# A change to a kernel

A Trainium2 kernel in raw Bass. Each change is traced through the code before it is run; then its result is given, and at the end why.

## The inputs

From the reference program:

~~~python
kernel_name = 'mk_recurrent_d1_jaxref_r4_c70a21'
~~~

The reference program's inputs, by name, type and shape:

~~~text
L0_attn_x: float32 [4, 1024, 256]
L0_attn_W_q: float32 [256, 256]
L0_attn_W_k: float32 [256, 256]
L0_attn_W_v: float32 [256, 256]
L0_attn_W_o: float32 [256, 256]
L0_ffn_wqkv: float32 [2, 256, 1536]
L0_ffn_q_scale: float32 [2, 64]
L0_ffn_k_scale: float32 [2, 64]
L0_ffn_wo: float32 [2, 512, 256]
L0_ffn_ln_g: float32 [2, 256]
L0_ffn_ln_b: float32 [2, 256]
L0_ffn_w1: float32 [2, 256, 1364]
L0_ffn_b1: float32 [2, 1364]
L0_ffn_w2: float32 [2, 682, 256]
L0_ffn_b2: float32 [2, 256]
~~~

## The kernel

This version passes the check below. Parts that the changes do not touch are left out, as marked.

~~~python
import numpy as np
import concourse.bass as bass
from concourse import mybir
from contextlib import ExitStack
F32 = mybir.dt.float32
F32R = mybir.dt.float32r
BF16 = mybir.dt.bfloat16
ALU = mybir.AluOpType
ACT = mybir.ActivationFunctionType
AX = mybir.AxisListType
P = 128
D = 256
KD = D // P
BATCH, SEQ = 4, 1024
TOK = BATCH * SEQ
TILES = TOK // P
TPB = SEQ // P
# ... lines 18 to 20 left out
CH, CD = 16, 16
GH = 4
CG = CH // GH
CS = CD ** -0.5
VW = 32
PAIRS = [(0, 0), (0, 1), (0, 2), (1, 0), (1, 1), (2, 0)]
SHIFT_ROW = len(PAIRS) * CD
SROWS = SHIFT_ROW + 2
LAYERS = 2
LH, LD = 8, 64
# ... lines 31 to 36 left out
ONE = 1
# ... lines 38 to 45 left out
def phase_project(nc, K, x, X, QKP, VA, wqk, wv):
    with ExitStack() as c:
        sb = lambda n, s, d: c.enter_context(nc.sbuf_tensor(n, s, d))
        ps = lambda n, s, d: c.enter_context(nc.psum_tensor(n, s, d))
        mine = []
        def sem(name):
            mine.append(c.enter_context(nc.semaphore(name)))
            return mine[-1]
# ... lines 54 to 70 left out
        w_loaded, w_hi, w_split = sem("p1_w_loaded"), sem("p1_w_hi"), sem("p1_w_split")
        x_loaded = [sem(f"p1_x_loaded{i}") for i in range(2)]
        stats = sem("p1_stats")
        mv_ready, ve_ready, rstd_ready = sem("p1_mv_ready"), sem("p1_ve_ready"), sem("p1_rstd_ready")
        xn_ready = sem("p1_xn_ready")
        xn_stored = [sem(f"p1_xn_stored{i}") for i in range(2)]
        t_ready, t_hi, t_lo = sem("p1_t_ready"), sem("p1_t_hi"), sem("p1_t_lo")
        q_ready, part0, rest_ready, part1, part2 = (
            sem("p1_q_ready"), sem("p1_part0"), sem("p1_rest_ready"), sem("p1_part1"), sem("p1_part2"))
        part_stored = [sem(f"p1_part_stored{i}") for i in range(2)]
        v_ready, v_copied, v_preset = sem("p1_v_ready"), sem("p1_v_copied"), sem("p1_v_preset")
        v_stored = [sem(f"p1_v_stored{i}") for i in range(2)]
# ... lines 83 to 93 left out
        def _(sp):
# ... lines 95 to 103 left out
            def rest_of(s, j, it):
# ... lines 105 to 108 left out
                sp.wait_ge(v_copied, ONE + 2 + s * 2 + 2)
                sp.dma_start(va_t[s], vaug[:, j].rearrange("p n h w -> p n (h w)")).then_inc(v_stored[j], 16)
            def step(s, j, it, final):
                store_xn(s, j, it)
                if not final and not (isinstance(s, int) and s >= SUPERS - 2):
                    sp.dma_start(xin[:, j], x_t[s + 2]).then_inc(x_loaded[j], 16)
                rest_of(s, j, it)
# ... lines 116 to 121 left out
        def _(pool):
            pool.memset(vaug[:, :, :, :, CD + 1:VW], 0.0).then_inc(v_preset, 1)
            pool.memset(vaug[:, :, :, :, CD:CD + 1], 1.0).then_inc(v_preset, 1)
            pool.sem_inc(part2, 2)
            def rstd_of(s, j):
                pool.wait_ge(mv_ready, ONE + (s + 1) * SUP)
                pool.sem_inc(K.passed, 1)
# ... lines 129 to 131 left out
            def step(s, j, it, final):
                if not final:
                    rstd_of(s + 1, 1 - j)
                for g in range(CG):
                    pool.wait_ge(part1, ONE + s * CG + g + 1)
                    pool.tensor_tensor(parts[:, g % 2, 2], rest[:, g % 2], parts[:, g % 2, 1],
                                       ALU.subtract).then_inc(part2, 1)
            steps(pool, lambda: rstd_of(0, 0), step, None)
        @block.scalar
        def _(act):
            act.wait_ge(w_loaded, ONE + 32)
            act.activation(whi[:, :, :], wst[:, :, :], ACT.Copy).then_inc(w_hi, 1)
            def hi_of(s, j):
                act.wait_ge(t_ready, ONE + s + 1)
                act.activation(thi[:, j], pT[:, :, :], ACT.Copy).then_inc(t_hi, 1)
            def step(s, j, it, final):
                if not final:
                    hi_of(s + 1, 1 - j)
                for g in range(CG):
                    u = s * CG + g
                    act.wait_ge(q_ready, ONE + u + 1)
                    act.wait_ge(part_stored[g % 2], ONE + (s * (CG // 2) + g // 2) * 16)
                    act.activation(parts[:, g % 2, 0], pQ[:, g], ACT.Copy).then_inc(part0, 1)
                    act.wait_ge(rest_ready, ONE + CG + u + 1)
                    act.activation(parts[:, g % 2, 1], rest[:, g % 2], ACT.Copy).then_inc(part1, 1)
            steps(act, lambda: hi_of(0, 0), step, None)
        @block.vector
        def _(dve):
# ... lines 160 to 163 left out
            dve.sem_inc(rest_ready, CG)
            dve.sem_inc(v_copied, 2)
            def normalise(s, j, it):
# ... lines 167 to 170 left out
                dve.sem_inc(K.passed, 1)
# ... lines 172 to 185 left out
            def step(s, j, it, final):
# ... lines 187 to 195 left out
                for v in range(2):
                    dve.wait_ge(v_ready, ONE + s * 2 + v + 1)
                    if v == 0:
                        dve.wait_ge(v_stored[j], ONE + it * 16)
                    dve.tensor_copy(vaug[:, j, 2 * v:2 * v + 2, :, 0:CD],
                                    pV[:, v].rearrange("p n (h w) -> p n h w", w=CD)).then_inc(v_copied, 1)
            steps(dve, first, step, None)
        @block.tensor
        def _(pe):
# ... lines 205 to 214 left out
            def step(s, j, it, final):
# ... lines 216 to 218 left out
                for g in range(CG):
# ... lines 220 to 222 left out
                    for i, (w, t, k) in enumerate(terms):
                        ins = pe.matmul(pQ[:, g], w[:, k, ws], t[:, j, k], start=i == 0, stop=i == len(terms) - 1)
                    ins.then_inc(q_ready, 1)
                for n in range(SUP):
                    v, o = n // 2, n % 2
                    if o == 0:
                        pe.wait_ge(v_copied, ONE + s * 2 + v + 1)
                    ts = slice(n * P, (n + 1) * P)
                    terms = [(t, w, k) for k in range(KD) for t, w in ((thi, whi), (thi, wlo), (tlo, whi))]
                    for i, (t, w, k) in enumerate(terms):
                        ins = pe.matmul(pV[:, v, o], t[:, j, k, ts], w[:, k, 512:768], start=i == 0, stop=i == len(terms) - 1)
                    if o == 1:
                        ins.then_inc(v_ready, 1)
            steps(pe, first, step, None)
def phase_causal(nc, K, QKP, VA, AO):
    ITERS = BATCH * CG
# ... lines 239 to 251 stand in the diff
        return q0, (half + 1) * HALF - q0
    with ExitStack() as c:
        sb = lambda n, s, d: c.enter_context(nc.sbuf_tensor(n, s, d))
        ps = lambda n, s, d: c.enter_context(nc.psum_tensor(n, s, d))
        mine = []
# ... lines 257 to 265 stand in the diff
        nm = sb("ca_nm", [P, TPB, GH], F32)
        nms = sb("ca_nms", [P, TPB, 2, GH], BF16)
        shift = sb("ca_shift", [2 * GH, SEQ], BF16)
        pr = sb("ca_pr", [P, 2, 2, 2, 512], F32)
        ot = sb("ca_ot", [P, 2, 512], F32)
        rec = sb("ca_rec", [P, 2, SUP, GH], F32)
        att = sb("ca_att", [P, 2, SUP, GH, CD], F32)
        pS = ps("ca_pS", [P, 2, 2, 512], F32)
# ... lines 274 to 281 stand in the diff
        ot_copied, rec_done = sem("ca_ot_copied"), sem("ca_rec_done")
        att_stored = [sem(f"ca_att_stored{i}") for i in range(2)]
        va_t = VA.rearrange("(b t p) (g c) -> b g p t c", b=BATCH, p=P, g=CG)
        ao_t = AO.rearrange("(b f t p) (g c) -> b f g p t c", b=BATCH, f=2, p=P, g=CG)
        LOADS = 2 * len(PAIRS) + 1
# ... lines 287 to 297 stand in the diff
            pool.wait_ge(made, ONE + 1)
            pool.memset(mask_q[:, :], 0.0).then_inc(made, 1)
            pool.memset(mask_k[:, :], 0.0).then_inc(made, 1)
            pool.memset(mx[:, :, :, :], BIG).then_inc(made, 1)
# ... lines 302 to 307 left out
        def _(sp):
            def load(n, u):
                b, g = n // CG, n % CG
                for r, (a, k) in enumerate(PAIRS):
                    rows = slice(r * CD, (r + 1) * CD)
                    src = QKP[n].rearrange("(z h d) c s -> z c d h s", z=2, h=GH)
                    sp.dma_start(qs[rows, u], src[0, a]).then_inc(loaded[u], 16)
                    sp.dma_start(ks[rows, u], src[1, k]).then_inc(loaded[u], 16)
                sp.dma_start(va[:, u], va_t[b, g]).then_inc(loaded[u], 16)
            def place_shift(u, jobs):
                sp.wait_ge(ring_free, ONE + RING + jobs)
                for part in range(2):
                    for h in range(GH):
                        sp.dma_start(qs[SHIFT_ROW + part:SHIFT_ROW + part + 1, u, h, :],
                                     shift[part * GH + h:part * GH + h + 1, :]).then_inc(shifted[u], 16)
            def store(n, half, jobs):
                sp.wait_ge(ring_free, ONE + RING + jobs)
                sp.dma_start(ao_t[n // CG, half, n % CG], att[:, half].rearrange("p t h d -> p t (h d)"))\
# ... lines 326 to 344 stand in the diff
        def _(pe):
            def ring(job, n):
                pe.wait_ge(ring_free, ONE + n * RJ + job + 1)
                return pR[job % RING]
            def maxima(idx, n, u, job):
                h, i, ch = MAXJOBS[idx]
                k0 = ch * 512
                w = min((i + 1) * P - k0, 512)
                bank = ring(*job)
                diag = k0 + w == (i + 1) * P
                ins = pe.matmul(bank[:, 0:w], qs[0:SHIFT_ROW, u, h, i * P:(i + 1) * P],
                                ks[0:SHIFT_ROW, u, h, k0:k0 + w], start=True, stop=not diag)
                if diag:
                    ins = pe.matmul(bank[:, w - P:w], K.identb[:, :], mask_q[:, :], start=False, stop=True)
                ins.then_inc(ring_full, 1)
            def turn_shift(n, job):
                pe.wait_ge(split_done, ONE + n + 1)
                view = ring(*job)[0:2 * GH, :].bitcast(BF16)
                for i in range(TPB):
                    ins = pe.transpose(view[:, i * P:(i + 1) * P], nms[:, i].rearrange("p a h -> p (a h)"),
                                       K.identb[:, :])
                ins.then_inc(ring_full, 1)
            def scores(n, u, k):
                half, j = STEPS[k]
                q0, w = span(k)
                for pair in range(2):
                    pe.wait_ge(p_ready, ONE + n * 2 * NSTEP + 2 * k + pair + 1)
# ... lines 372 to 379 left out
            def weighted(n, u, k):
                half, j = STEPS[k]
                q0, w = span(k)
                o = q0 - half * HALF
                pe.wait_ge(p_ready, ONE + 2 + n * 2 * NSTEP + 2 * k + 2)
                if j == 0:
                    pe.wait_ge(ot_copied, ONE + n * 2 + half)
                last = j == (half + 1) * (TPB // 2) - 1
                for h in range(GH):
                    ins = pe.matmul(pO[h * VW:(h + 1) * VW, o:o + w], va[:, u, j, h * VW:(h + 1) * VW],
                                    pr[:, k % 2, h // 2, h % 2, 0:w], start=j == 0, stop=last)
                ins.then_inc(pv_done, 1)
            def turn_out(n, half, job):
                pe.wait_ge(ot_copied, ONE + n * 2 + half + 1)
                bank = ring(*job)
                for t in range(SUP):
                    ins = pe.transpose(bank[:, t * P:(t + 1) * P], ot[:, half, t * P:(t + 1) * P], K.ident[:, :])
                ins.then_inc(ring_full, 1)
            def first():
                pe.wait_ge(loaded[0], ONE + LOADS * 16)
# ... lines 400 to 433 stand in the diff
                        act.wait_ge(s_ready, ONE + n * 2 * NSTEP + 2 * k + pair + 1)
# ... lines 435 to 448 stand in the diff
            def take_max(idx, job):
                h, i, ch = MAXJOBS[idx]
                w = min((i + 1) * P - ch * 512, 512)
                jb, n = job
                dve.wait_ge(ring_full, ONE + n * RJ + jb + 1)
                dve.tensor_reduce(mx[:, i, h, ch:ch + 1], pR[jb % RING][:, 0:w], AX.X, ALU.max,
                                  negate=True).then_inc(ring_free, 1)
            def split(n, jobs_before):
                dve.wait_ge(ring_free, ONE + RING + jobs_before)
                dve.tensor_tensor(nm[:, :, :], mx[:, :, :, 0], mx[:, :, :, 1], ALU.min).then_inc(min_done, 1)
                dve.wait_ge(min_done, ONE + n + 1)
                dve.tensor_copy(nms[:, :, 0], nm[:, :, :]).then_inc(hi_done, 1)
                dve.wait_ge(hi_done, ONE + n + 1)
                dve.tensor_tensor(nms[:, :, 1], nm[:, :, :], nms[:, :, 0], ALU.subtract).then_inc(split_done, 1)
            def take_shift(job):
                jb, m = job
                dve.wait_ge(ring_full, ONE + m * RJ + jb + 1)
                dve.tensor_copy(shift[:, :], pR[jb % RING][0:2 * GH, :].bitcast(BF16)).then_inc(ring_free, 1)
            def take_out(n, half, job):
                jb, m = job
                dve.wait_ge(ring_full, ONE + m * RJ + jb + 1)
                v = pR[jb % RING][:, :].rearrange("p (t h c) -> p t h c", t=SUP, h=GH)
                dve.reciprocal(rec[:, half], v[:, :, :, CD]).then_inc(rec_done, 1)
                dve.wait_ge(rec_done, ONE + n * 2 + half + 1)
                dve.wait_ge(att_stored[half], ONE + n * 16)
                dve.tensor_tensor(att[:, half], v[:, :, :, 0:CD],
                                  rec[:, half, :, :, None].broadcast_to([P, SUP, GH, CD]),
                                  ALU.mult).then_inc(ring_free, 1)
            def first():
                for idx in range(NJ):
# ... lines 479 to 506 stand in the diff
     tc, tsn, rr, qkn, v, kt, qz, nmax, sums, rsum, pe_, pn, pt, oth, otl, x1, pX, pS) = W.tensors
    qkv_st, qkv_hi, qkv_lo = W.weights
    base, masks = K.base, K.masks
    S = W.sems
    g0 = layer * NW
    def steps(e, step):
        with e.Fori(0, NW // 4 - 1) as it:
# ... lines 514 to 517 left out
    def ahead(w, j, it, n):
        if isinstance(w, int) and w + n >= NW:
            return None
        return w + n, (j + n) % 4, it + (j + n) // 4
    with nc.Block() as block:
        @block.sync
        def _(sp):
            sp.dma_start(qkv_st[:, :, :], wqkv[layer].rearrange("(k p) n -> p k n", p=P)).then_inc(S["w_loaded"], 16)
            sp.dma_start(wo_st[:, :, :], wo[layer].rearrange("(k p) n -> p k n", p=P)).then_inc(S["w_loaded"], 16)
            for i, src in enumerate((q_scale, k_scale)):
                for r in range(2):
                    row = src[layer]
                    for hf in range(2):
                        o = (hf ^ r) * (LD // 2)
                        sp.dma_start(scales[:, 2 * i + r, hf * (LD // 2):(hf + 1) * (LD // 2)],
                                     row[o:o + LD // 2][None, :].broadcast_to([P, LD // 2])).then_inc(S["w_loaded"], 16)
            def load(w, j, it):
                r0 = stage_row(2 * layer, w)
                sp.dma_start(xt[:, j], X[bass.ds(r0, P), :]).then_inc(S["x_loaded"][j], 16)
                sp.dma_start(hs[:, j], X[bass.ds(r0 - 1, P), P:D]).then_inc(S["x_loaded"][j], 16)
            for w in range(4):
                load(w, w, 0)
            def step(w, j, it):
                sp.wait_ge(S["x1_ready"], ONE + 2 + g0 + w + 1)
                sp.dma_start(X[bass.ds(stage_row(2 * layer + 1, w), P), :], x1[:, j % 2])\
                  .then_inc(S["x1_stored"][j % 2], 16)
                nxt = ahead(w, j, it, 4)
                if nxt:
                    load(*nxt)
# ... lines 547 to 549 left out
            sp.sem_inc(K.passed, 1)
        @block.gpsimd
        def _(pool):
            def squares(w, j, it):
                pool.wait_ge(S["k_copied"], ONE + g0 + w + 1)
                pool.wait_ge(S["ss_ready"], ONE + g0 + w)
                pool.tensor_tensor(sq[:, :], qk[:, j % 2], qk[:, j % 2], ALU.mult).then_inc(S["sq_ready"], 1)
            def rotated(w, j, it):
                pool.wait_ge(S["added"], ONE + g0 + w)
                t = w % TPB
                for z in range(2):
                    src = qk[:, j % 2, z * INNER:(z + 1) * INNER].rearrange("p (h f d) -> p h f d", f=2, d=LD // 2)
                    dst = tsn[:, z * INNER:(z + 1) * INNER].rearrange("p (h f d) -> p h f d", f=2, d=LD // 2)
                    s = tab[:, t, 2 * z + 1].rearrange("p (f d) -> p f d", f=2)[:, None].broadcast_to([P, LH, 2, LD // 2])
                    pool.tensor_tensor(dst, src[:, :, ::-1, :], s, ALU.mult).then_inc(S["ts_ready"], 1)
                pool.wait_ge(S["ss_ready"], ONE + g0 + w + 1)
                pool.sem_inc(K.passed, 1)
# ... lines 567 to 579 stand in the diff
                    rotated(*nxt)
            pool.memset(qz[:, :, :], 0.0).then_inc(S["cleared"], 1)
            pool.memset(kt[:, :, 1], 0.0).then_inc(S["cleared"], 1)
            pool.memset(v[:, 3], 0.0).then_inc(S["cleared"], 1)
            pool.wait_ge(S["tab_ready"], ONE + layer + 1)
# ... lines 585 to 591 stand in the diff
        def _(act):
            act.wait_ge(S["w_loaded"], ONE + (layer + 1) * 10 * 16)
            act.activation(qkv_hi[:, :, :], qkv_st[:, :, :], ACT.Copy).then_inc(S["w_hi"], 1)
            act.activation(wo_hi[:, :, :], wo_st[:, :, :], ACT.Copy).then_inc(S["w_hi"], 1)
            def turned(w, j, it):
                act.wait_ge(S["t_ready"], ONE + g0 + w + 1)
                act.activation(thi[:, j % 2], pX[:, 0, 0:D].rearrange("p (k t) -> p k t", k=KD), ACT.Copy)\
                   .then_inc(S["t_hi"], 1)
            def copy_q(w, j, it):
                act.wait_ge(S["q_ready"], ONE + g0 + w + 1)
                act.activation(qk[:, j % 2, 0:INNER], pX[:, 1], ACT.Copy).then_inc(S["q_copied"], 1)
            def copy_k(w, j, it):
                act.wait_ge(S["k_ready"], ONE + g0 + w + 1)
                act.activation(qk[:, j % 2, INNER:2 * INNER], pX[:, 2], ACT.Copy).then_inc(S["k_copied"], 1)
            def exps(w, j, it, hf):
                act.wait_ge(S["max_ready"], ONE + 2 * (g0 + w) + hf + 1)
                for h in range(4 * hf, 4 * hf + 4):
                    ins = act.activation(pe_[:, h], pS[:, h // 2, h % 2], ACT.Exp, bias=nmax[:, h:h + 1],
                                         accum_out=sums[:, h:h + 1])
                ins.then_inc(S["exp_done"], 1)
            def copy_p(w, j, it, ch):
                act.wait_ge(S["pt_ready"], ONE + 4 * (g0 + w) + ch + 1)
                act.activation(pt[:, ch], pX[:, (0, 1, 3, 0)[ch]], ACT.Copy).then_inc(S["pt_even"], 1)
            def copy_kt(w, j, it):
# ... lines 616 to 626 stand in the diff
                a1 = ahead(w, j, it, 1)
                a3 = ahead(w, j, it, 3)
                exps(w, j, it, 0)
                if a2:
                    copy_q(*a2)
# ... lines 632 to 643 stand in the diff
        @block.vector
        def _(dve):
            dve.wait_ge(S["w_hi"], ONE + 2 * layer + 2)
            dve.tensor_tensor(qkv_lo[:, :, :], qkv_st[:, :, :], qkv_hi[:, :, :].bitcast(F32), ALU.subtract)\
               .then_inc(S["w_split"], 1)
            dve.tensor_tensor(wo_lo[:, :, :], wo_st[:, :, :], wo_hi[:, :, :].bitcast(F32), ALU.subtract)\
               .then_inc(S["w_split"], 1)
            dve.tensor_tensor(tab[:, :, :, :].rearrange("p t f d -> p t (f d)"),
                              base[:, :, :, :].rearrange("p t f d -> p t (f d)"),
                              scales[:, :, :].rearrange("p f d -> p (f d)")[:, None, :].broadcast_to([P, TPB, 4 * LD]),
                              ALU.mult).then_inc(S["tab_ready"], 1)
            def lo_of(w, j, it):
# ... lines 656 to 664 stand in the diff
                t = w % TPB
                c = tab[:, t].rearrange("p (z f) d -> p z f d", z=2)[:, :, 0][:, :, None, :].broadcast_to([P, 2, LH, LD])
                dve.tensor_tensor(tc[:, :].rearrange("p (z h d) -> p z h d", z=2, h=LH),
                                  qk[:, j % 2].rearrange("p (z h d) -> p z h d", z=2, h=LH), c, ALU.mult)\
                   .then_inc(S["tc_ready"], 1)
            def sum_squares(w, j, it):
                dve.wait_ge(S["sq_ready"], ONE + g0 + w + 1)
                dve.wait_ge(S["ssc_ready"], ONE + g0 + w)
                dve.tensor_reduce(ss[:, j % 2], sq[:, :].rearrange("p (h d) -> p h d", d=LD), AX.X, ALU.add)\
# ... lines 674 to 678 left out
                dve.tensor_tensor(rr[:, :], tc[:, :], tsn[:, :], ALU.add).then_inc(S["added"], 1)
            def unit(w, j, it):
                dve.wait_ge(S["added"], ONE + g0 + w + 1)
                dve.wait_ge(S["rs_ready"], ONE + g0 + w + 1)
                dve.tensor_tensor(qkn[:, :].rearrange("p (h d) -> p h d", d=LD),
# ... lines 684 to 703 stand in the diff
            def lo_out(w, j, it):
                dve.wait_ge(S["ot_hi"], ONE + g0 + w + 1)
                dve.tensor_tensor(otl[:, :], pX[:, 2], oth[:, :].bitcast(F32), ALU.subtract).then_inc(S["ot_lo"], 1)
            def residual(w, j, it):
                dve.wait_ge(S["wo_ready"], ONE + g0 + w + 1)
                dve.wait_ge(S["x1_stored"][j % 2], ONE + (layer * (NW // 2) + (w // 2)) * 16)
                dve.tensor_tensor(x1[:, j % 2], pX[:, 0, 0:D], xt[:, j], ALU.add).then_inc(S["x1_ready"], 1)
# ... lines 711 to 741 stand in the diff
                    add(*a2)
                if a1:
                    maxima(*a1, 0)
                if a3:
                    lo_of(*a3)
                if a1:
                    maxima(*a1, 1)
            steps(dve, step)
        @block.tensor
        def _(pe):
            def turn_h(w, j, it):
# ... lines 753 to 755 left out
                pe.transpose(pX[:, 0, 0:P], xt[:, j, 0:P], K.ident[:, :])
                pe.transpose(pX[:, 0, P:D], hs[:, j], K.ident[:, :]).then_inc(S["t_ready"], 1)
            def project(w, j, it):
                pe.wait_ge(S["t_lo"], ONE + g0 + w + 1)
                for z in range(3):
# ... lines 761 to 766 left out
                    else:
                        pe.wait_ge(S["qt_copied"], ONE + g0 + w)
                        pe.wait_ge(S["v_copied"], ONE + g0 + w)
# ... lines 770 to 774 left out
                    ins.then_inc((S["q_ready"], S["k_ready"], S["v_ready"])[z], 1)
            def turn_p(w, j, it, ch, bank):
                pe.wait_ge(S["pn_ready"], ONE + 2 * (g0 + w) + ch // 2 + 1)
# ... lines 778 to 782 left out
            def values(w, j, it, ch):
# ... lines 784 to 795 left out
            def attend(w, j, it):
# ... lines 797 to 805 left out
                pe.wait_ge(S["v_copied"], ONE + g0 + last)
                pe.wait_ge(S["qt_copied"], ONE + 1 + g0 + w + 1)
# ... lines 808 to 812 left out
            def turn_qk(w, j, it):
# ... lines 814 to 820 left out
                pe.wait_ge(S["v_copied"], ONE + g0 + last)
                for ch in range(4):
                    ins = pe.transpose(pX[:, 3, ch * P:(ch + 1) * P], qkn[:, ch * P:(ch + 1) * P], K.ident[:, :])
                ins.then_inc(S["qt_ready"], 1)
# ... lines 825 to 831 left out
            def score(w, j, it, hf):
                if hf == 0:
                    pe.wait_ge(S["kt_copied"], ONE + 1 + g0 + w + 1)
                    pe.wait_ge(S["qt_copied"], ONE + 1 + g0 + w + 1)
                pe.wait_ge(S["exp_done"], ONE + 2 * (g0 + w) + hf + 1)
                kind = it % 2 if j == 0 else (2 if j % 2 else 1)
# ... lines 838 to 845 left out
            pe.wait_ge(S["cleared"], ONE + 3 * layer + 3)
# ... lines 847 to 853 left out
            def step(w, j, it):
                a1, a2, a3 = (ahead(w, j, it, n) for n in (1, 2, 3))
# ... lines 856 to 868 left out
def phase_feed(nc, K, W, F, layer, X, ln_g, ln_b, w1, b1, w2, b2):
# ... lines 870 to 876 left out
    S = F.sems
    g0 = layer * NS
# ... lines 879 to 888 left out
    with nc.Block() as block:
        @block.sync
        def _(sp):
            def load(dst, src, columns=False):
                sp.dma_start(dst, src, allow_slow_non_contiguous=columns).then_inc(S["w_loaded"], 16)
# ... lines 894 to 899 left out
            sp.wait_ge(S["cleared"], ONE + 3 * layer + 3)
# ... lines 901 to 915 left out
            def store(s, j):
                sp.wait_ge(S["x2_ready"], ONE + 2 + SUP * (g0 + s + 1))
                sp.dma_start(X[bass.ds(row(2 * layer + 2, s), N), :].rearrange("(n p) d -> p n d", p=P), x2[:, j])\
                  .then_inc(S["x2_stored"][j], 16)
# ... lines 920 to 925 left out
            def step(s, j, it):
                if within(s, 2) is not None:
                    sp.wait_ge(S["hn_ready"], ONE + g0 + s + 1)
                    load_h(s + 2, j)
                store(s - 1, 1 - j)
                if within(s, 1) is not None:
                    sp.wait_ge(S["xb_ready"], ONE + g0 + s)
                    load_x(s + 1, 1 - j)
# ... lines 934 to 936 left out
            sp.sem_inc(K.passed, 1)
        @block.gpsimd
        def _(pool):
            pool.memset(w1_st[:, :, HA + HID:2 * HA], 0.0).then_inc(S["cleared"], 1)
            pool.memset(w2_st[:, HC - 1], 0.0).then_inc(S["cleared"], 1)
            pool.memset(b1g[:, :], 0.0).then_inc(S["cleared"], 1)
            def rstd_of(s, j):
                pool.wait_ge(S["mv_ready"], ONE + (g0 + s + 1) * SUP)
                pool.sem_inc(K.passed, 1)
# ... lines 946 to 953 left out
            def split(s, j, ch):
                u = (g0 + s) * HC + ch
                pool.wait_ge(S["act_ready"], ONE + 2 + u + 1)
                pool.sem_inc(K.passed, 1)
                pool.tensor_scalar(ahi[:, j, ch], af[:, ch % 2], 1.0, None, ALU.mult).then_inc(S["a_hi"], 1)
                pool.wait_ge(S["a_hi"], ONE + u + 1)
                pool.tensor_tensor(alo[:, j, ch], af[:, ch % 2], ahi[:, j, ch].bitcast(F32), ALU.subtract)\
                    .then_inc(S["a_lo"], 1)
# ... lines 962 to 970 left out
            def step(s, j, it):
                if within(s, 0) is not None:
                    body(s, j, it)
# ... lines 974 to 978 left out
        def _(act):
            act.wait_ge(S["w_loaded"], ONE + (layer + 1) * 10 * 16)
            act.wait_ge(S["cleared"], ONE + 3 * layer + 3)
            act.activation(w1_hi[:, :, :], w1_st[:, :, :], ACT.Copy).then_inc(S["w_hi"], 1)
            act.activation(w2_hi[:, :, :], w2_st[:, :, :], ACT.Copy).then_inc(S["w_hi"], 1)
            def turned(s, j):
# ... lines 985 to 990 left out
                act.activation(thi[:, j], hf[:, :, :], ACT.Copy).then_inc(S["t_hi"], 1)
# ... lines 992 to 1001 left out
            def step(s, j, it):
                if within(s, 1) is not None:
                    turned(s + 1, 1 - j)
                if within(s, 0) is not None:
                    gelus(s, j)
            steps(act, step)
        @block.vector
        def _(dve):
# ... lines 1010 to 1014 left out
            def normalise(s, j, it):
# ... lines 1016 to 1019 left out
                dve.sem_inc(K.passed, 1)
# ... lines 1021 to 1027 left out
            def lo_of(s, j):
                dve.wait_ge(S["t_hi"], ONE + g0 + s + 1)
                dve.tensor_tensor(tlo[:, j], hf[:, :, :], thi[:, j].bitcast(F32), ALU.subtract).then_inc(S["t_lo"], 1)
            def gated(s, j, ch):
# ... lines 1032 to 1034 left out
                dve.scalar_tensor_tensor(af[:, ch % 2], pH[:, ch % 2, 0], b1a[:, ch:ch + 1], gl[:, ch % 2],
                                         ALU.add, ALU.mult).then_inc(S["act_ready"], 1)
# ... lines 1037 to 1052 left out
            def step(s, j, it):
                if within(s, 1) is not None:
                    lo_of(s + 1, 1 - j)
                if within(s, 0) is not None:
                    body(s, j, it)
                residual(s - 1, 1 - j, it - 1 + j)
            steps(dve, step)
        @block.tensor
        def _(pe):
# ... lines 1062 to 1094 left out
            def step(s, j, it):
                if within(s, 1) is not None:
                    turn(s + 1, 1 - j)
                if within(s, 0) is not None:
                    up(s, j)
                down(s - 1, 1 - j)
            steps(pe, step)
def phase_output(nc, K, AO, X, x, wo, out):
    with ExitStack() as c:
        sb = lambda n, s, d: c.enter_context(nc.sbuf_tensor(n, s, d))
        ps = lambda n, s, d: c.enter_context(nc.psum_tensor(n, s, d))
        mine = []
        def sem(name):
            mine.append(c.enter_context(nc.semaphore(name)))
            return mine[-1]
# ... lines 1110 to 1122 left out
        w_loaded, w_hi, w_split = sem("p3_w_loaded"), sem("p3_w_hi"), sem("p3_w_split")
        a_loaded = [sem(f"p3_a_loaded{i}") for i in range(2)]
        f_loaded = [sem(f"p3_f_loaded{i}") for i in range(2)]
        stored = [sem(f"p3_stored{i}") for i in range(2)]
        t_ready, t_hi, t_lo = sem("p3_t_ready"), sem("p3_t_hi"), sem("p3_t_lo")
        o_ready, prod_ready, gate_ready, res_ready = (
            sem("p3_o_ready"), sem("p3_prod_ready"), sem("p3_gate_ready"), sem("p3_res_ready"))
# ... lines 1130 to 1138 left out
        def _(sp):
            sp.dma_start(wst[:, :, :], wo.rearrange("(k p) n -> p k n", p=P)).then_inc(w_loaded, 16)
            def load(s, j):
                sp.dma_start(a[:, j], tiles(AO)[s]).then_inc(a_loaded[j], 16)
                r0 = 2 * LAYERS * ST_ROWS + s * SUP * P + s // 2 + 1
                sp.dma_start(f[:, j], X[bass.ds(r0, SUP * P), :].rearrange("(n p) d -> p n d", p=P))\
                  .then_inc(f_loaded[j], 16)
                sp.dma_start(xi[:, j], tiles(x)[s]).then_inc(f_loaded[j], 16)
            load(0, 0)
            load(1, 1)
            def step(s, j, it, more):
                sp.wait_ge(res_ready, ONE + s + 1)
                sp.dma_start(tiles(out)[s], res[:, j]).then_inc(stored[j], 16)
                if not (isinstance(s, int) and s + 2 >= SUPERS):
                    load(s + 2, j)
# ... lines 1154 to 1157 left out
        def _(act):
            act.wait_ge(w_loaded, ONE + 16)
            act.activation(whi[:, :, :], wst[:, :, :], ACT.Copy).then_inc(w_hi, 1)
            def hi_of(s, j):
                act.wait_ge(t_ready, ONE + s + 1)
                act.activation(thi[:, j], pT[:, :, :], ACT.Copy).then_inc(t_hi, 1)
            hi_of(0, 0)
            def step(s, j, it, more):
                if more:
                    hi_of(s + 1, 1 - j)
                act.wait_ge(f_loaded[j], ONE + (it + 1) * 32)
                act.activation(gate[:, j], f[:, j], ACT.Silu).then_inc(gate_ready, 1)
            steps(act, step)
        @block.vector
        def _(dve):
# ... lines 1173 to 1179 left out
            dve.sem_inc(prod_ready, 2)
            def step(s, j, it, more):
                if more:
                    lo_of(s + 1, 1 - j)
                dve.wait_ge(gate_ready, ONE + s + 1)
                for v in range(2):
                    dve.wait_ge(o_ready, ONE + 2 * s + v + 1)
                    dve.tensor_tensor(prod[:, j, 2 * v:2 * v + 2], pO[:, v], gate[:, j, 2 * v:2 * v + 2],
                                      ALU.mult).then_inc(prod_ready, 1)
                dve.wait_ge(prod_ready, ONE + 2 + 2 * s + 2)
                dve.wait_ge(stored[j], ONE + it * 16)
                dve.tensor_tensor(res[:, j], prod[:, j], xi[:, j], ALU.add).then_inc(res_ready, 1)
            steps(dve, step)
        @block.tensor
        def _(pe):
# ... lines 1195 to 1229 left out
    sb = lambda n, s, d: c.enter_context(nc.sbuf_tensor("w_" + n, s, d))
# ... lines 1231 to 1244 left out
        ps("pX", [P, 4, 512], F32), ps("pS", [P, 4, 2, 2 * P], F32))
def feed_tensors(nc, c, F):
    sb = lambda n, s, d: c.enter_context(nc.sbuf_tensor("f_" + n, s, d))
# ... lines 1248 to 1259 left out
def program(nc, x, wqk, wv, woc, wqkv, wo, q_scale, k_scale, ln_g, ln_b, w1, b1, w2, b2, tables, out):
    with ExitStack() as c:
        sb = lambda n, s, d: c.enter_context(nc.sbuf_tensor(n, s, d))
# ... lines 1263 to 1266 left out
        K = Named()
        K.passed = c.enter_context(nc.semaphore("passed"))
        K.ident = sb("ident", [P, P], F32)
        K.identb = sb("identb", [P, P], BF16)
        K.mhalf = sb("mhalf", [P, 2 * LH], F32)
        K.zeros = sb("zeros", [(2 * LAYERS + 1) * BATCH, D], F32)
        K.masks = sb("masks", [P, 3, 4 * P], BF16)
        K.base = sb("base", [P, TPB, 4, LD], F32)
# ... lines 1275 to 1286 left out
        with nc.Block() as block:
            @block.gpsimd
            def _(pool):
# ... lines 1290 to 1311 left out
            def _(dve):
# ... lines 1313 to 1318 left out
            def _(sp):
# ... lines 1320 to 1339 left out
def rotary_tables():
    f = np.float32
    half = np.arange(0, LD, 2, dtype=f)
# ... lines 1343 to 1346 left out
    scale = base[None, :] ** ((t - SEQ // 2) / f(P // 2))[:, None]
# ... lines 1348 to 1372 left out
~~~

## The check

Each version is built for the chip and then run in the instruction-level simulator with its race detector on. The run must end, and the outputs must be finite and agree with the reference within bounds. A version can fail by a data race, a semaphore race, a deadlock, NaN or inf, wrong values, a read of memory that it has not written, or a refusal by the build. The simulator fills memory that was never written with NaN and refuses most reads of bytes that still belong to an earlier tile. The race detector takes semaphore waits and drains, with what follows from them, as order. Queue order serves between TensorE's matmuls and transposes, except in the row-tile case below; on another engine it does not order a compute instruction's write after an earlier compute instruction's read, whatever the distance. It also counts as data races, when nothing orders them, two engines on one PSUM bank and 32-partition quadrant, reads included; two matmuls from different row tiles of one tiling mode into one bank and quadrant; and two Pool instructions in which different Q7 cores both read or both write the same 16 partitions, the cores being counted from each operand's start partition. A wait on an engine's compute instruction covers its earlier compute instructions. Most reads of SBUF or PSUM bytes last written under another tensor's name are refused, padding included.

## Change 1, to the kernel above

~~~diff
--- before.py
+++ after.py
@@ -239,13 +239,34 @@
     RING = 3
     MAXJOBS = [(h, i, ch) for i in range(TPB) for h in range(GH) for ch in range(1 + i // 4)]
     NJ = len(MAXJOBS)
-    PER = 5
+    FIRST = 3
+    PER = [2, 4, 4, 4, 4, 5, 5, 5, 6, 6, 0, 0]
     STEPS = [(0, j) for j in range(TPB // 2)] + [(1, j) for j in range(TPB)]
     NSTEP = len(STEPS)
-    SHIFT_STEP = 10
+    SHIFT_STEP = 9
+    LATE_STEP = 1
     OUT_STEP = 5
     RJ = NJ + 3
     HALF = SEQ // 2
+    SLOTS = 3
+    LOOPS = (ITERS - 2) // SLOTS
+    def plan(started, more):
+        at, chunk, index = {}, 0, NJ if started else NJ + 1
+        for k in range(-1, NSTEP):
+            todo = []
+            if more:
+                for _ in range(FIRST if k < 0 else PER[k]):
+                    todo.append(("max", chunk))
+                    chunk += 1
+                if k == SHIFT_STEP:
+                    todo.append(("shift", 0))
+            if k == LATE_STEP and started:
+                todo.append(("out", 1))
+            if k == OUT_STEP:
+                todo.append(("out", 0))
+            at[k] = [(index + i, *t) for i, t in enumerate(todo)]
+            index += len(todo)
+        return at, index
     def span(k):
         half, j = STEPS[k]
         q0 = max(half * HALF, j * P)
@@ -257,9 +278,9 @@
         def sem(name):
             mine.append(c.enter_context(nc.semaphore(name)))
             return mine[-1]
-        qs = sb("ca_qs", [SROWS, 2, GH, SEQ], BF16)
-        ks = sb("ca_ks", [SROWS, 2, GH, SEQ], BF16)
-        va = sb("ca_va", [P, 2, TPB, GH * VW], F32)
+        qs = sb("ca_qs", [SROWS, SLOTS, GH, SEQ], BF16)
+        ks = sb("ca_ks", [SROWS, SLOTS, GH, SEQ], BF16)
+        va = sb("ca_va", [P, SLOTS, TPB, GH * VW], F32)
         mask_q = sb("ca_mask_q", [P, P], BF16)
         mask_k = sb("ca_mask_k", [P, P], BF16)
         mx = sb("ca_mx", [P, TPB, GH, 2], F32)
@@ -274,8 +295,8 @@
         pR = [ps(f"ca_pR{i}", [P, 512], F32) for i in range(RING)]
         pO = ps("ca_pO", [P, 512], F32)
         made = sem("ca_made")
-        loaded = [sem(f"ca_loaded{i}") for i in range(2)]
-        shifted = [sem(f"ca_shifted{i}") for i in range(2)]
+        loaded = [sem(f"ca_loaded{i}") for i in range(SLOTS)]
+        shifted = [sem(f"ca_shifted{i}") for i in range(SLOTS)]
         ring_full, ring_free = sem("ca_ring_full"), sem("ca_ring_free")
         min_done, hi_done, split_done = sem("ca_min_done"), sem("ca_hi_done"), sem("ca_split_done")
         s_ready, p_ready, pv_done = sem("ca_s_ready"), sem("ca_p_ready"), sem("ca_pv_done")
@@ -287,11 +308,12 @@
         block = c.enter_context(nc.Block())
         def run(e, first, step):
             first()
-            with e.Fori(0, ITERS // 2 - 1) as it:
-                for u in range(2):
-                    step(it * 2 + u, u, it, True)
-            step(ITERS - 2, 0, ITERS // 2 - 1, True)
-            step(ITERS - 1, 1, ITERS // 2 - 1, False)
+            step(0, 0, 0, False, True)
+            with e.Fori(0, LOOPS) as it:
+                for u in range(1, SLOTS + 1):
+                    step(it * SLOTS + u, u % SLOTS, it + u // SLOTS, True, True)
+            for n in range(LOOPS * SLOTS + 1, ITERS):
+                step(n, n % SLOTS, n // SLOTS, True, n < ITERS - 1)
         @block.gpsimd
         def _(pool):
             pool.memset(ks[SHIFT_ROW:SROWS, :, :, :], 1.0).then_inc(made, 1)
@@ -326,19 +348,20 @@
                   .then_inc(att_stored[half], 16)
             def first():
                 sp.wait_ge(made, ONE + 6)
-                load(0, 0)
-                load(1, 1)
+                for n in range(SLOTS):
+                    load(n, n)
                 place_shift(0, NJ + 1)
-            def step(n, u, it, more):
-                start = n * RJ + NJ + 1
-                store(n, 0, start + (OUT_STEP * PER if more else 0) + 1)
-                if more:
-                    place_shift(1 - u, start + 1 + NJ + 1)
-                store(n, 1, start + (RJ if more else 2))
-                if not (isinstance(n, int) and n + 2 >= ITERS):
-                    sp.wait_ge(pv_done, ONE + (n + 1) * NSTEP)
-                    load(n + 2, u)
+            def step(n, u, it, started, more):
+                at, _ = plan(started, more)
+                for job, kind, half in sum(at.values(), []):
+                    if kind == "out":
+                        store(n - half, half, n * RJ + job + 1)
+                    elif kind == "shift":
+                        place_shift((u + 1) % SLOTS, n * RJ + job + 1)
+                    if kind == "out" and half == 1 and not (isinstance(n, int) and n - 1 + SLOTS >= ITERS):
+                        load(n - 1 + SLOTS, (u - 1) % SLOTS)
             run(sp, first, step)
+            store(ITERS - 1, 1, ITERS * RJ + NJ)
             for half in range(2):
                 sp.wait_ge(att_stored[half], ONE + ITERS * 16)
         @block.tensor
@@ -400,34 +423,34 @@
                 for idx in range(NJ):
                     maxima(idx, 0, 0, (idx, 0))
                 turn_shift(0, (NJ, 0))
-            def step(n, u, it, more):
-                job = [NJ + 1]
-                def take():
-                    job[0] += 1
-                    return job[0] - 1, n
+            def step(n, u, it, started, more):
+                at, _ = plan(started, more)
+                def do(jobs):
+                    for job, kind, which in jobs:
+                        if kind == "max":
+                            maxima(which, n + 1, (u + 1) % SLOTS, (job, n))
+                        elif kind == "shift":
+                            turn_shift(n + 1, (job, n))
+                        else:
+                            turn_out(n - which, which, (job, n))
                 if more:
-                    pe.wait_ge(loaded[1 - u], ONE + (it + 1 + u) * LOADS * 16)
+                    pe.wait_ge(loaded[(u + 1) % SLOTS], ONE + (it + 1 + (u + 1) // SLOTS) * LOADS * 16)
+                do(at[-1])
                 pe.wait_ge(shifted[u], ONE + (it + 1) * 2 * GH * 16)
-                idx = 0
                 for k in range(NSTEP):
                     scores(n, u, k)
                     if k:
                         weighted(n, u, k - 1)
-                    if k == OUT_STEP:
-                        turn_out(n, 0, take())
-                    if more:
-                        for _ in range(min(PER, NJ - idx)):
-                            maxima(idx, n + 1, 1 - u, take())
-                            idx += 1
-                        if k == SHIFT_STEP:
-                            turn_shift(n + 1, take())
-                weighted(n, u, NSTEP - 1)
-                turn_out(n, 1, take())
+                    elif started:
+                        weighted(n - 1, (u - 1) % SLOTS, NSTEP - 1)
+                    do(at[k])
             pe.wait_ge(made, ONE + 6)
             run(pe, first, step)
+            weighted(ITERS - 1, (ITERS - 1) % SLOTS, NSTEP - 1)
+            turn_out(ITERS - 1, 1, (NJ, ITERS))
         @block.scalar
         def _(act):
-            def step(n, u, it, more):
+            def step(n, u, it, started, more):
                 for k in range(NSTEP):
                     q0, w = span(k)
                     for pair in range(2):
@@ -435,14 +458,16 @@
                         act.wait_ge(pv_done, ONE + n * NSTEP + max(k - 1, 0))
                         act.activation(pr[:, k % 2, pair, :, 0:w], pS[:, pair, :, 0:w], ACT.Exp,
                                        scale=CS).then_inc(p_ready, 1)
+                    if k == 0 and started:
+                        copy_out(n - 1, 1)
                     if k == TPB // 2:
                         copy_out(n, 0)
-                copy_out(n, 1)
             def copy_out(n, half):
                 act.wait_ge(pv_done, ONE + n * NSTEP + (TPB // 2, NSTEP)[half])
                 act.activation(ot[:, half], pO[:, :], ACT.Copy).then_inc(ot_copied, 1)
             act.sem_inc(p_ready, 2)
             run(act, lambda: None, step)
+            copy_out(ITERS - 1, 1)
         @block.vector
         def _(dve):
             start_at_one(dve, mine)
@@ -479,28 +504,22 @@
                     take_max(idx, (idx, 0))
                 split(0, NJ)
                 take_shift((NJ, 0))
-            def step(n, u, it, more):
-                job = [NJ + 1]
-                def take():
-                    job[0] += 1
-                    return job[0] - 1, n
-                idx = 0
-                for k in range(NSTEP):
-                    if k == OUT_STEP:
-                        take_out(n, 0, take())
-                    if more:
-                        for _ in range(min(PER, NJ - idx)):
-                            take_max(idx, take())
-                            idx += 1
-                            if idx == NJ:
-                                split(n + 1, n * RJ + job[0])
-                        if k == SHIFT_STEP:
-                            dve.wait_ge(shifted[u], ONE + (it + 1) * 2 * GH * 16)
-                            take_shift(take())
-                take_out(n, 1, take())
+            def step(n, u, it, started, more):
+                at, _ = plan(started, more)
+                for job, kind, which in sum(at.values(), []):
+                    if kind == "max":
+                        take_max(which, (job, n))
+                        if which == NJ - 1:
+                            split(n + 1, n * RJ + job + 1)
+                    elif kind == "shift":
+                        dve.wait_ge(shifted[u], ONE + (it + 1) * 2 * GH * 16)
+                        take_shift((job, n))
+                    else:
+                        take_out(n - which, which, (job, n))
             dve.wait_ge(made, ONE + 6)
             dve.sem_inc(ring_free, RING)
             run(dve, first, step)
+            take_out(ITERS - 1, 1, (NJ, ITERS))
 def phase_window(nc, K, W, layer, X, wqkv, wo, q_scale, k_scale):
     NW = TILES
     (wo_st, wo_hi, wo_lo, scales, tab, xt, hs, thi, tlo, qk, sq, ss, ssc, rs,
@@ -567,13 +586,6 @@
                 pool.tensor_scalar(ssc[:, :], ss[:, j % 2], 1e-24, None, ALU.max).then_inc(S["ssc_ready"], 1)
                 pool.wait_ge(S["ssc_ready"], ONE + g0 + w + 1)
                 pool.tensor_tensor(rs[:, j % 2], ssc[:, :], K.mhalf[:, :], ALU.pow).then_inc(S["rs_ready"], 1)
-            def scale(w, j, it):
-                for hf in range(2):
-                    pool.wait_ge(S["rsum_ready"], ONE + 2 * (g0 + w) + hf + 1)
-                    pool.sem_inc(K.passed, 1)
-                    for h in range(4 * hf, 4 * hf + 4):
-                        ins = pool.tensor_scalar(pn[:, h], pe_[:, h], rsum[:, h:h + 1], None, ALU.mult)
-                    ins.then_inc(S["pn_ready"], 1)
             def rope(nxt):
                 if nxt:
                     squares(*nxt)
@@ -585,7 +597,6 @@
             rope((0, 0, 0))
             rope((1, 1, 0))
             def step(w, j, it):
-                scale(w, j, it)
                 rope(ahead(w, j, it, 2))
             steps(pool, step)
         @block.scalar
@@ -616,11 +627,23 @@
                 act.wait_ge(S["kt_ready"], ONE + g0 + w + 1)
                 act.activation(kt[:, :, j % 2], pX[:, 1].rearrange("p (c t) -> p c t", c=4), ACT.Copy)\
                    .then_inc(S["kt_copied"], 1)
+            def copy_v(w, j, it):
+                act.wait_ge(S["v_ready"], ONE + g0 + w + 1)
+                act.activation(v[:, j], pX[:, 3], ACT.Copy).then_inc(S["v_copied"], 1)
+            def copy_qz(w, j, it):
+                act.wait_ge(S["qt_ready"], ONE + g0 + w + 1)
+                for r in range(2):
+                    rows = slice(r * LD, (r + 1) * LD)
+                    ins = act.activation(qz[rows, r:LH:2, :], pX[rows, 3].rearrange("p (c t) -> p c t", c=4), ACT.Copy)
+                ins.then_inc(S["qt_copied"], 1)
+            act.wait_ge(S["cleared"], ONE + 3 * layer + 3)
             for w in range(2):
                 turned(w, w, 0)
                 copy_q(w, w, 0)
                 copy_k(w, w, 0)
+                copy_v(w, w, 0)
             copy_kt(0, 0, 0)
+            copy_qz(0, 0, 0)
             turned(2, 2, 0)
             def step(w, j, it):
                 a2 = ahead(w, j, it, 2)
@@ -632,12 +655,14 @@
                 exps(w, j, it, 1)
                 if a2:
                     copy_k(*a2)
+                    copy_v(*a2)
                 copy_p(w, j, it, 0)
                 copy_p(w, j, it, 2)
                 act.wait_ge(S["ot_ready"], ONE + g0 + w + 1)
                 act.activation(oth[:, :], pX[:, 2], ACT.Copy).then_inc(S["ot_hi"], 1)
                 if a1:
                     copy_kt(*a1)
+                    copy_qz(*a1)
                 if a3:
                     turned(*a3)
             steps(act, step)
@@ -656,9 +681,6 @@
                 dve.wait_ge(S["t_hi"], ONE + g0 + w + 1)
                 dve.tensor_tensor(tlo[:, j % 2], pX[:, 0, 0:D].rearrange("p (k t) -> p k t", k=KD),
                                   thi[:, j % 2].bitcast(F32), ALU.subtract).then_inc(S["t_lo"], 1)
-            def copy_v(w, j, it):
-                dve.wait_ge(S["v_ready"], ONE + g0 + w + 1)
-                dve.tensor_copy(v[:, j], pX[:, 3]).then_inc(S["v_copied"], 1)
             def cosines(w, j, it):
                 dve.wait_ge(S["k_copied"], ONE + g0 + w + 1)
                 dve.wait_ge(S["added"], ONE + g0 + w)
@@ -684,20 +706,18 @@
                                   rr[:, :].rearrange("p (h d) -> p h d", d=LD),
                                   rs[:, j % 2][:, :, None].broadcast_to([P, 2 * LH, LD]), ALU.mult)\
                    .then_inc(S["qkn_ready"], 1)
-            def copy_qz(w, j, it):
-                dve.wait_ge(S["qt_ready"], ONE + g0 + w + 1)
-                for r in range(2):
-                    rows = slice(r * LD, (r + 1) * LD)
-                    ins = dve.tensor_copy(qz[rows, r:LH:2, :], pX[rows, 3].rearrange("p (c t) -> p c t", c=4))
-                ins.then_inc(S["qt_copied"], 1)
             def maxima(w, j, it, hf):
                 dve.wait_ge(S["s_ready"], ONE + 2 * (g0 + w) + hf + 1)
                 dve.tensor_reduce(nmax[:, 4 * hf:4 * hf + 4],
                                   pS[:, 2 * hf:2 * hf + 2].rearrange("p b h k -> p (b h) k"), AX.X, ALU.max,
                                   negate=True).then_inc(S["max_ready"], 1)
-            def inverse(w, j, it, hf):
+            def normalise(w, j, it, hf):
                 dve.wait_ge(S["exp_done"], ONE + 2 + 2 * (g0 + w) + hf + 1)
                 dve.reciprocal(rsum[:, 4 * hf:4 * hf + 4], sums[:, 4 * hf:4 * hf + 4]).then_inc(S["rsum_ready"], 1)
+                dve.wait_ge(S["rsum_ready"], ONE + 2 * (g0 + w) + hf + 1)
+                for h in range(4 * hf, 4 * hf + 4):
+                    ins = dve.tensor_scalar(pn[:, h], pe_[:, h], rsum[:, h:h + 1], None, ALU.mult)
+                ins.then_inc(S["pn_ready"], 1)
             def copy_p(w, j, it, ch):
                 dve.wait_ge(S["pt_ready"], ONE + 4 * (g0 + w) + ch + 1)
                 dve.tensor_copy(pt[:, ch], pX[:, (0, 1, 3, 0)[ch]]).then_inc(S["pt_odd"], 1)
@@ -711,31 +731,25 @@
             dve.wait_ge(S["cleared"], ONE + 3 * layer + 3)
             for w in range(2):
                 lo_of(w, w, 0)
-                copy_v(w, w, 0)
                 cosines(w, w, 0)
                 sum_squares(w, w, 0)
                 add(w, w, 0)
                 if w == 0:
                     unit(0, 0, 0)
-            copy_qz(0, 0, 0)
             maxima(0, 0, 0, 0)
             lo_of(2, 2, 0)
             maxima(0, 0, 0, 1)
             def step(w, j, it):
                 a1, a2, a3 = (ahead(w, j, it, n) for n in (1, 2, 3))
-                inverse(w, j, it, 0)
-                inverse(w, j, it, 1)
                 if a1:
                     unit(*a1)
-                if a2:
-                    copy_v(*a2)
+                normalise(w, j, it, 0)
+                normalise(w, j, it, 1)
                 copy_p(w, j, it, 1)
                 copy_p(w, j, it, 3)
                 lo_out(w, j, it)
                 if a2:
                     cosines(*a2)
-                if a1:
-                    copy_qz(*a1)
                 residual(w, j, it)
                 if a2:
                     sum_squares(*a2)
~~~

### Trace

**Step 1. Hunks in order.**
- Causal constants: `FIRST`, `PER` as a list, `SHIFT_STEP` 9, `LATE_STEP` 1, `SLOTS` 3, `LOOPS`, and `plan`, which numbers the ring jobs.
- `qs`, `ks`, `va`, `loaded`, `shifted`: two slots become three.
- `run`: step 0, a loop of three steps per trip, then a tail.
- SP: three preloads, plan-driven stores, shifts and loads, and one trailing `store`.
- PE: plan-driven ring jobs; the last `weighted` and `turn_out` of an iteration move into the next step; trailing pair.
- ACT: `copy_out(n - 1, 1)` moves after k = 0 of the next step; trailing call.
- DVE: plan-driven `take_*`; trailing `take_out`.
- Window phase: Pool `scale` goes to DVE `normalise` (`pn`, `rsum`); `copy_v` and `copy_qz` go from DVE to ACT (`v`, `qz`, pX bank 3).

**Step 2. Constants.** `ITERS` = 4·4 = 16. `MAXJOBS` has 4·4·1 + 4·4·2 = 48 entries, so `NJ` = 48 and `RJ` = 51. `PER` sums to 2+4+4+4+4+5+5+5+6+6 = 45, plus `FIRST` 3 gives 48: every maximum is taken once. All 48 are issued by k = 9, and the shift is appended after them at k = 9. `LOOPS` = 14 // 3 = 4, covering n = 1..12; the tail covers 13, 14 and 15. 51 is a multiple of `RING` = 3, so `job % RING` matches the global job number.

**Step 3. Space.** `qs` and `ks` grow from 16384 to 24576 bytes per partition each, `va` from 8192 to 12288: 20480 bytes more. The printed causal tensors come to roughly 90 KiB, against about 208 KiB usable. Part of what else may be alive is left out, so the total cannot be formed.

**Step 4. Does each slot get its own load and shift counts?** For n = 3 (u = 3 in trip 0) the call is `step(3, 0, 1, True, True)`; `shifted[0]` is awaited at ONE + 2·8·16, its second use. For n = 2, u = 2, it = 0: `loaded[0]` is awaited at ONE + (0+1+1)·LOADS·16, the second load of slot 0. That load is `load(n - 1 + SLOTS, ...)` in step 1, for iteration 3 into slot 0. It follows `store(0, 1, ...)`, whose `ring_free` wait covers `take_out(0, 1)`. That consumed a PE transpose issued after `weighted(0, ..., 11)`, and a wait on a PE instruction covers its earlier ones. The old readers of slot 0 are finished.

**Step 5. Is `pO` or `pr` overwritten early by the delayed last product?** In step n PE issues scores k = 0, then `weighted(n - 1, ..., 11)`. ACT's exp for k = 0 waits `pv_done` ≥ ONE + 12n, which includes that product; the product needs only exps of n-1, so there is no cycle. It reads `pr` half 1, next written by exp k = 1, later on ACT and with the same wait value. `copy_out(n - 1, 1)` comes after exp k = 0; `weighted(n, u, 0)` starts `pO` only at `ot_copied` ≥ ONE + 2n, which includes that copy. `turn_out(n - 1, 1)` waits for the same 2n. These close.

**Step 6. Ring numbering, first trips.** `first` uses jobs 0..48. Step 0 is not started: index begins at 49, with 48 maxima + shift + out 0 = 50 jobs, 49..98. Step 1 begins at 51 + 48 = 99. It has 51 jobs, 99..149, and step 2 begins at 102 + 48 = 150. The numbering is continuous. A middle step such as 7 begins at 357 + 48 = 405 and ends at 455; step 8 begins at 456. Step 14 ends at 714 + 98 = 812.

**Step 7. Ring numbering, last step.** Step 15 has `more` False and `started` True. Its plan holds only `("out", 1)` at k = 1 and `("out", 0)` at k = 5: jobs 48 and 49, global 813 and 814. The next continuous number is 815. The trailing calls use `turn_out(ITERS - 1, 1, (NJ, ITERS))`, global 16·51 + 48 = 864. Does anything fill the 49 missing numbers?

**Step 8. The wait.** `ring` does `pe.wait_ge(ring_free, ONE + n * RJ + job + 1)`, here 1 + 864 + 1 = 866. `ring_free` starts at ONE, gains `dve.sem_inc(ring_free, RING)` = 3, and then one per `take_max`, `take_shift` or `take_out`. Before the trailing job the frees are 49 (first) + 50 (step 0) + 14·51 = 714 (steps 1..14) + 2 (step 15) = 815. The value is 1 + 3 + 815 = 819, which is 47 short of 866. `split` increments other semaphores only.

**Step 9. Can another engine raise it?** DVE's trailing `take_out(ITERS - 1, 1, (NJ, ITERS))` waits `ring_full` ≥ ONE + 865; PE has signalled 815 times, and its next increment sits behind its own blocked wait. SP's trailing `store(ITERS - 1, 1, ITERS * RJ + NJ)` waits `ring_free` ≥ 1 + 3 + 864 = 868, also out of reach. The removed code gave this job the next free number by `take()`, and its store counted `2` when `more` was False. PE waits for DVE and DVE for PE, for ever. ACT's `copy_out(15, 1)` can still complete but touches neither semaphore.

**Step 10. Any race in the causal phase before that?** `mx` for n+1 is first written at k = -1. Its previous readers in `split(n)` are covered by DVE's own `min_done` wait. `take_shift` waits `shifted[u]` for iteration n before rewriting `shift`, so the earlier row DMAs have read it. SP's waits are non-decreasing within a step: out 1, out 0, shift. `ot[:, 1]` is rewritten after a `pv_done` wait on a PE instruction later than the transposes that read it. Nothing is open in the printed lines.

**Step 11. Window phase, briefly.** DVE's `rsum` is read after its own `rsum_ready` wait. `pn` is rewritten after DVE's `copy_p` waited for `pt_ready` of chunk 3, covering the transposes. `pe_` is rewritten by ACT after `max_ready` of a DVE instruction following `normalise`. ACT waits `cleared` before writing the memset `v` and `qz`. All moved operands are legal: ACT and DVE may read PSUM, and the Trainium skill puts ScalarE and VectorE queues in FIFO issue, with the order here taken from the waits. Several PE bank waits in this phase are left out, as is the order of phases in `program`.

**Step 12. Weighing.** The missing 49 job numbers block PE on every schedule at the end of the causal phase. No printed line gives an earlier race or a build refusal. The forecast is a hang, with PE stuck at `ring_free` ≥ 866 against 819.

Verdict before the run: it deadlocks (chance of passing: 3 in 100).

### Result

The version deadlocked.

~~~text
DeadlockException: Deadlock detected!
simulate(): machine quiescent with 14 timeline(s) still parked — deadlock:
  Core 0: DVE waits for PE, PE waits for DVE.
  The program has branches, so an instruction said to be still to come may never run.
  Core 0: DVE is stuck at I-6398 (Reciprocal, kernel.py:496): ca_ring_full (Sem209) is 816 and must be >= 866. PE I-4393 (Matmult, kernel.py:419) would add 1, but comes 3 instructions after I-4390, where PE is stuck.
  Core 0: PE is stuck at I-4390 (Matmult, kernel.py:419): ca_ring_free (Sem210) is 819 and must be >= 866. DVE I-6401 (TensorTensor, kernel.py:499) would add 1, but comes 2 instructions after I-6398, where DVE is stuck.
  Core 0: SP is stuck at I-1613 (DMACopy, kernel.py:347): ca_ring_free (Sem210) is 819 and must be >= 868. DVE I-6401 (TensorTensor, kernel.py:499) would add 1, but comes 2 instructions after I-6398, where DVE is stuck.
  Core 0: PL is stuck at I-6416 (EventSemaphore, just after kernel.py:327): bar
~~~

## Trying a fix

Steps 7 to 9 found it: `(NJ, ITERS)` asks PE and DVE for 866 where `ca_ring_free` holds 819 and `ca_ring_full` 816, and SP's store wants 868. The repair must give all three trailing calls the next job, 815: `(NJ + 2, ITERS - 1)`, stored after 816 jobs.

~~~diff
--- before.py
+++ after.py
@@ -362,5 +362,5 @@
                         load(n - 1 + SLOTS, (u - 1) % SLOTS)
             run(sp, first, step)
-            store(ITERS - 1, 1, ITERS * RJ + NJ)
+            store(ITERS - 1, 1, ITERS * RJ)
             for half in range(2):
                 sp.wait_ge(att_stored[half], ONE + ITERS * 16)
@@ -448,5 +448,5 @@
             run(pe, first, step)
             weighted(ITERS - 1, (ITERS - 1) % SLOTS, NSTEP - 1)
-            turn_out(ITERS - 1, 1, (NJ, ITERS))
+            turn_out(ITERS - 1, 1, (NJ + 2, ITERS - 1))
         @block.scalar
         def _(act):
@@ -520,5 +520,5 @@
             dve.sem_inc(ring_free, RING)
             run(dve, first, step)
-            take_out(ITERS - 1, 1, (NJ, ITERS))
+            take_out(ITERS - 1, 1, (NJ + 2, ITERS - 1))
 def phase_window(nc, K, W, layer, X, wqkv, wo, q_scale, k_scale):
     NW = TILES
~~~

PE now waits for `ring_free` 817 against 819, DVE for `ring_full` 817, which PE's increment from 816 supplies, and SP for 820, which the last multiplication supplies. Job 50 takes bank 2, next after 49 in bank 1. The deadlock hid the window phase, where `copy_v`, `copy_qz` and `normalise` changed engines. Their printed waits look closed, but several PE bank waits are left out, so some risk of a second fault remains. Chance of passing: 86 in 100.

The patched version passed the check.

The check passed, so the ring arithmetic holds in the simulator, and no second fault appeared in the window phase; the patched version was not run on a chip. The patch cures the fault: the three calls now name the job that really comes next. It gives up nothing of the change, neither the three slots nor the delayed last product, and no other printed line shows the same slip.

## Why change 1 failed

The rule comes from the code: a wait can pass only if the increments that can precede it reach its value. Before the change, `take()` numbered this job by counting the jobs issued in the step, and the store counted `2` when `more` was False, so the number could not run ahead of the jobs. These are plain semaphore waits, so a chip would hang too (not run).

The trace in hindsight. The forecast before the run was right, by the real cause; steps 7 to 9 decided it. The open doubt of step 3 on space was already settled when change 1 was built and ran; the patched version's pass agrees, for the simulator only, with step 10, which left none on causal races. It also settles, there, the moved window copies of step 11. Steps 3 and 11 rested in part on left-out lines, which the trace said. The try's sentence that the deadlock hid the window phase does so too, since the order of phases in `program` is left out.

To carry over. When a software-pipelined loop peels its last job into an epilogue and job numbers feed cumulative semaphore waits, count the jobs that the shortened last iteration really issues and compare the epilogue's number with that total on every engine that uses it.
